# A change to a kernel

A Trainium2 kernel in Tile for eight cores. Each change is traced through the code before it is run; then its result is given, and at the end why.

## The inputs

From the reference program:

~~~python
kernel_name = 'mk_seq_postln_d1_jaxref_r8_33ce8c'
_drawn_inputs = setup_float32
def setup_float32(seed: int=0):
    np.random.seed(seed)
    _w = jnp.asarray
    def _L0_attn_setup():
        import math
        import jax, jax.numpy as jnp
        import numpy as np
        B, C, D = (4, 256, 128)
        DQ = DV = 64
        H = 16
        key = jax.random.key(0)
        kx, kq, kk, kv, kw = jax.random.split(key, 5)
        x = jax.random.normal(kx, (B, C, D), dtype=jnp.float32)
        Q = jax.random.normal(kq, (DQ, D, H), dtype=jnp.float32) / math.sqrt(D)
        K = jax.random.normal(kk, (DQ, D, H), dtype=jnp.float32) / math.sqrt(D)
        V = jax.random.normal(kv, (DV, D, H), dtype=jnp.float32) / math.sqrt(D)
        W = jax.random.normal(kw, (D, DV, H), dtype=jnp.float32) / math.sqrt(DV)
        return {'x': x, 'Q': Q, 'K': K, 'V': V, 'W': W}
    _L0_attn_in = _L0_attn_setup()
    def _L0_ffn_setup():
        import jax, jax.numpy as jnp
        import numpy as np
        TOP_K = 2
        key = jax.random.key(0)
        k1, k2, k3, k4 = jax.random.split(key, 4)
        B, T, D, F, E = (2, 128, 128, 256, 8)
        x = jax.random.normal(k1, (B, T, D), dtype=jnp.float32)
        Wg = jax.random.normal(k2, (D, E), dtype=jnp.float32) * 0.02
        W1 = jax.random.normal(k3, (E, D, F), dtype=jnp.float32) * 0.02
        W2 = jax.random.normal(k4, (E, F, D), dtype=jnp.float32) * 0.02
        return {'x': x, 'Wg': Wg, 'W1': W1, 'W2': W2}
    _L0_ffn_in = _L0_ffn_setup()
    _d = {'L0_attn_x': _L0_attn_in['x'], 'L0_attn_Q': _L0_attn_in['Q'], 'L0_attn_K': _L0_attn_in['K'], 'L0_attn_V': _L0_attn_in['V'], 'L0_attn_W': _L0_attn_in['W'], 'L0_ffn_Wg': _L0_ffn_in['Wg'], 'L0_ffn_W1': _L0_ffn_in['W1'], 'L0_ffn_W2': _L0_ffn_in['W2']}
    _x0 = _d['L0_attn_x']
    _d['L0_attn_x'] = jax.random.normal(jax.random.fold_in(jax.random.key(0), 1), (4, 512, 128), dtype=_x0.dtype)
    del _x0
    return _d
def setup_float32(seed=0):
    import zlib
    import numpy as np
    out = dict(_drawn_inputs(seed))
    spreads = {}
    factors = {'L0_attn_Q': 8.0, 'L0_attn_K': 8.0}
    for name, (base, spread) in spreads.items():
        noise = np.random.default_rng([zlib.crc32(name.encode()), seed]).standard_normal(out[name].shape)
        drawn = base * np.exp(spread * noise) if base else spread * noise
        out[name] = jnp.asarray(drawn.astype(out[name].dtype))
    for name, factor in factors.items():
        out[name] = (out[name] * factor).astype(out[name].dtype)
    return out
def setup_inputs():
    return {k: jnp.asarray(v).astype(jnp.bfloat16) for k, v in setup_float32(0).items()}
~~~

## The kernel

This version passes the check below.

~~~python
from contextlib import ExitStack
from concourse import bass, mybir
from concourse.libnrt import PhysicalAddress, get_dma_mask_from_physical, logical_to_physical_core_id
from concourse.masks import make_identity
BF = mybir.dt.bfloat16
F32 = mybir.dt.float32
I32 = mybir.dt.int32
ACT = mybir.ActivationFunctionType
ALU = mybir.AluOpType
ET = mybir.EngineType
AX = mybir.AxisListType
HD = [p + 4 * j for p in range(4) for j in range(2)]
BASE = (0, 384, 768, 512)
CHIP = [list(range(8))]
def input_shard_spec():
    heads = (None, None, "hbm")
    return {
        "L0_attn_x": (("core_a", "core_b"), None, None),
        "L0_attn_Q": heads,
        "L0_attn_K": heads,
        "L0_attn_V": heads,
    }
def kernel(tc, ins, outs):
    nc = tc.nc
    out = outs[0]
    x, Q, K, V, W = (ins["L0_attn_" + n] for n in "xQKVW")
    Wg, W1, W2 = ins["L0_ffn_Wg"], ins["L0_ffn_W1"], ins["L0_ffn_W2"]
    with (
        tc.sbuf_pool(name="const", bufs=1) as cp,
        tc.sbuf_pool(name="work", bufs=3) as wp,
        tc.psum_pool(name="ps", bufs=5) as pp,
        tc.psum_pool(name="py", bufs=2) as py,
        tc.psum_pool(name="pz", bufs=1) as pz,
        tc.manual_schedule(engines={ET.PE, ET.Activation, ET.DVE, ET.SP, ET.Pool}),
        ExitStack() as stack,
    ):
        Qs = cp.tile([64, 128, 8], BF, name="Qs")
        Ks = cp.tile([64, 128, 8], BF, name="Ks")
        nc.gpsimd.dma_start(out=Ks[:], in_=K[:])
        ident = cp.tile([128, 128], BF, name="ident")
        make_identity(nc, ident[:])
        mask = cp.tile([128, 128], BF, name="mask")
        nc.gpsimd.memset(mask[:], 1.0)
        for odd in range(2):
            half = mask[64 * odd : 64 * odd + 64, :].rearrange("p (a b) -> p a b", a=2)
            nc.gpsimd.affine_select(out=half, in_=half, compare_op=ALU.is_ge, fill=0.0, base=-odd, pattern=[[odd, 2], [1, 64]], channel_multiplier=-1)
        Vs = cp.tile([64, 128, 8], BF, name="Vs")
        Ws = cp.tile([128, 64, 16], BF, name="Ws")
        xs = cp.tile([128, 2, 256], BF, name="xs")
        nc.sync.dma_start(out=xs[:], in_=x[0].rearrange("(kb p two) d -> p kb (two d)", p=128, two=2))
        nc.scalar.dma_start(out=Qs[:], in_=Q[:])
        h_act = nc.scalar.partition_id() % 2
        nc.scalar.preload_act_table_set("natural_log_exp_and_others")
        nc.sync.dma_start(out=Vs[:], in_=V[:])
        nc.sync.dma_start(out=Ws[:], in_=W[:])
        W1s = cp.tile([128, 8, 256], BF, name="W1s")
        W2s = cp.tile([128, 8, 2, 128], BF, name="W2s")
        Wgs = cp.tile([128, 8], BF, name="Wgs")
        nc.gpsimd.dma_start(out=Wgs[:], in_=Wg[:])
        nc.sync.dma_start(out=W1s[:], in_=W1[:].rearrange("e d f -> d e f"))
        nc.sync.dma_start(out=W2s[:], in_=W2[:].rearrange("e (c f) d -> f e c d", c=2))
        warm = cp.tile([128, 512], BF, name="warm")
        nc.vector.memset(warm[:], 0.0)
        h = nc.vector.partition_id() % 2
        eps = cp.tile([128, 1], F32, name="eps")
        nc.gpsimd.memset(eps[:], 1e-5)
        NP = 4
        P = [cp.tile([128, 1280], BF, name=f"P{n}") for n in range(NP)]
        vsb = cp.tile([128, 4, 8, 65], BF, name="vsb")
        nc.gpsimd.memset(vsb[:, :, :, 64:65], 16.0)
        cent = cp.tile([128, 128], BF, name="cent")
        chalf = cp.tile([128, 128], BF, name="chalf")
        never = cp.tile([128, 128], BF, name="never")
        mean = cp.tile([128, 1], BF, name="mean")
        nc.gpsimd.memset(mean[:], 1.0 / 128.0)
        nc.gpsimd.tensor_scalar(cent[:], ident[:], 1.0 / 128.0, None, op0=ALU.subtract)
        nc.gpsimd.tensor_scalar(chalf[:], cent[:], 0.5, None, op0=ALU.mult)
        every2 = [cp.tile([128, 8, 2, 128], BF, name=f"every{n}") for n in range(2)]
        nc.gpsimd.memset(every2[0][:], 0.0)
        Wr = cp.tile([128, 2, 64, 8], BF, name="Wr")
        nc.gpsimd.tensor_copy(Wr[:], Ws[:].rearrange("p v (c h) -> p c v h", c=2))
        theirs = cp.tile([128, 256], BF, name="theirs")
        other = cp.tile([128, 256], BF, name="other")
        yb = [cp.tile([128, 6, 64, 2], BF, name=f"yb{p}") for p in range(3)]
        yb3 = [cp.tile([128, 2, 64, 2], BF, name=f"yb3{mine}") for mine in range(2)]
        xo = cp.tile([128, 2, 128], BF, name="xo")
        oth = [cp.tile([128, 256], BF, name=f"oth{p}") for p in range(4)]
        bads = cp.tile([128, 8], F32, name="bads")
        def flat(ap):
            return ap.rearrange("p a b -> p (a b)")
        def keep_warm(n, tile):
            for _ in range(n):
                nc.tensor.matmul(tile[:, 0:512], lhsT=warm[:, 0:128], rhs=warm[:], start=True, stop=True, skip_group_check=True)
        wz = pz.tile([128, 512], F32, tag="z", name="wz")
        keep_warm(4, wz)
        M = cp.tile([128, 8, 128], BF, name="M")
        def mprep(lo, hi, copy):
            pm = pp.tile([128, 512], F32, tag="ps", name="pm")
            for hd in range(lo, hi):
                j = hd - lo
                nc.tensor.matmul(pm[:, 128 * j : 128 * j + 128], lhsT=Qs[:, :, HD[hd]], rhs=Ks[:, :, HD[hd]], start=True, stop=True)
            copy(flat(M[:, lo:hi, :]), pm[:, 0 : 128 * (hi - lo)])
        xT = cp.tile([128, 4, 128], BF, name="xT")
        def xtrans():
            pt = pp.tile([128, 1024], BF, tag="ps", name="pt")
            pv5 = pt[:, 0:512].rearrange("p (kb kk two q) -> p kb kk two q", kb=2, kk=2, two=2)
            for kb in range(2):
                for two in range(2):
                    nc.tensor.transpose(pv5[:, kb, :, two, :], xs[:, kb, 128 * two : 128 * two + 128], ident[:])
            nc.vector.tensor_copy(flat(xT[:]), pt[:, 0:512])
        def stay(n):
            keep_warm(n, pp.tile([128, 512], F32, tag="ps", name="idle"))
        qs = {}
        def qproj(s):
            q = wp.tile([128, 512], BF, name="q", bufs=4)
            if s == 0:
                for half, copy in ((0, nc.vector.tensor_copy), (1, nc.scalar.copy)):
                    pq = pp.tile([128, 512], F32, tag="ps", name="pq")
                    nc.tensor.matmul(pq[:, 0:256], lhsT=M[:, s, :], rhs=flat(xT[:, 2 * half : 2 * half + 2, :]), start=True, stop=True)
                    copy(q[:, 256 * half : 256 * half + 256], pq[:, 0:256])
            else:
                pq = pp.tile([128, 512], F32, tag="ps", name="pq")
                nc.tensor.matmul(pq[:], lhsT=M[:, s, :], rhs=flat(xT[:]), start=True, stop=True)
                nc.vector.tensor_copy(q[:], pq[:])
            qs[s] = q
        VT = cp.tile([128, 8, 64], BF, name="VT")
        def vtrans():
            pt = pp.tile([128, 1024], BF, tag="ps", name="pt")
            for j in range(8):
                nc.tensor.transpose(pt[:, 64 * j : 64 * j + 64], Vs[:, :, HD[j]], ident[0:64, 0:64])
            nc.vector.tensor_copy(flat(VT[:]), pt[:, 0:512])
        def vproj(k, copy):
            pv = pp.tile([128, 512], F32, tag="ps", name="pv")
            nc.tensor.matmul(pv[:], lhsT=xT[:, k, :], rhs=flat(VT[:]), start=True, stop=True)
            copy(vsb[:, k, :, 0:64], pv[:].rearrange("p (a b) -> p a b", a=8))
        WT = cp.tile([128, 8, 128], BF, name="WT")
        def wtrans(c, pool, tag):
            pt = pool.tile([128, 512], F32, tag=tag, name="pt")
            for j in range(4):
                nc.tensor.matmul(pt[:, 128 * j : 128 * j + 128], lhsT=Wr[:, c].rearrange("p v h -> p (v h)")[:, j::4], rhs=cent[:], start=True, stop=True)
            return lambda: nc.scalar.copy(flat(WT[:, bass.ds(4 * h_act if c == 0 else 4 - 4 * h_act, 4), :]), pt[:])
        SC = 1.0 / 128.0
        def expo(dst, src):
            nc.scalar.activation(dst, src, ACT.Exp, scale=SC)
        def scores(s, between=lambda: None):
            q, Pb = qs.pop(s), P[s % NP]
            last = s == 7
            def hide(block):
                if last:
                    nc.tensor.matmul(block, lhsT=ident[:], rhs=never[:], start=False, stop=True, skip_group_check=True)
            a = pp.tile([128, 512], F32, tag="ps", name="sa")
            nc.tensor.matmul(a[:], lhsT=xT[:, 0, :], rhs=q[:], start=True, stop=True)
            expo(Pb[:, 0:512], a[:])
            nc.gpsimd.tensor_tensor(Pb[:, 0:128], Pb[:, 0:128], mask[:], op=ALU.mult)
            between()
            b = pp.tile([128, 512], F32, tag="ps", name="sb")
            nc.tensor.matmul(b[:, 0:384], lhsT=xT[:, 1, :], rhs=q[:, 128:512], start=True, stop=not last, skip_group_check=True)
            hide(b[:, 0:128])
            nc.tensor.matmul(b[:, 384:512], lhsT=xT[:, 3, :], rhs=q[:, 384:512], start=True, stop=not last, skip_group_check=True)
            hide(b[:, 384:512])
            expo(Pb[:, 512:1024], b[:])
            if not last:
                d = Pb[:, 512:1280].rearrange("p (a c) -> p a c", a=2)[:, :, 0:128]
                nc.gpsimd.tensor_tensor(d, d, mask[:, None, :].to_broadcast([128, 2, 128]), op=ALU.mult)
            c = pp.tile([128, 512], F32, tag="ps", name="sc")
            nc.tensor.matmul(c[:, 0:256], lhsT=xT[:, 2, :], rhs=q[:, 256:512], start=True, stop=not last, skip_group_check=True)
            hide(c[:, 0:128])
            expo(Pb[:, 1024:1280], c[:, 0:256])
            if s < 6:
                nc.gpsimd.tensor_tensor(Pb[:, 1024:1152], Pb[:, 1024:1152], mask[:], op=ALU.mult)
        def last_masks(s):
            nc.vector.tensor_tensor(P[s % NP][:, 1024:1152], P[s % NP][:, 1024:1152], mask[:], op=ALU.mult)
        rec = cp.tile([128, 8, 4, 1], F32, name="rec")
        yT = cp.tile([128, 8, 256], BF, name="yT")
        def pv(s):
            Pb = P[s % NP]
            y = pp.tile([128, 512], F32, tag="ps", name="y") if s == 7 else py.tile([128, 512], F32, tag="y", name="y")
            yr = y[:, 0:260].rearrange("p (a b) -> p a b", a=4)
            first = True
            for k in (0, 1, 3, 2):
                for t in [*range(k + 1, 4), k]:
                    o = BASE[k] + 128 * t
                    nc.tensor.matmul(yr[:, t, :], lhsT=Pb[:, o : o + 128], rhs=vsb[:, k, s, :], start=first, stop=True, skip_group_check=True)
                    first = False
            yr_of[s] = yr
        yr_of = {}
        def normal(s):
            yr, p, j = yr_of.pop(s), s // 2, s % 2
            nc.vector.reciprocal(rec[:, s], yr[:, :, 64:65])
            nc.vector.tensor_tensor(yb[p][:, bass.ds(2 - 2 * h, 4), :, j], yr[:, :, 0:64], rec[:, s].to_broadcast([128, 4, 64]), op=ALU.mult)
        def invert(s, mine):
            nc.vector.reciprocal(rec[:, s, 2 * mine : 2 * mine + 2], yr_of[s][:, bass.ds(2 * h if mine else 2 - 2 * h, 2), 64:65])
        def normal_half(s, mine):
            nc.vector.tensor_tensor(yb3[mine][:, :, :, s % 2], yr_of[s][:, bass.ds(2 * h if mine else 2 - 2 * h, 2), 0:64], rec[:, s, 2 * mine : 2 * mine + 2].to_broadcast([128, 2, 64]), op=ALU.mult)
        def own(p):
            return flat2(yb[p][:, 2:4] if p < 3 else yb3[1][:])
        def flat2(ap):
            return ap.rearrange("p t v j -> p (t v j)")
        def send_heads(ps):
            for arm in tc.SwitchCoreId([ET.Pool], n=128):
                peer = logical_to_physical_core_id(arm.logical ^ 1, arm.node_id_4)
                pa = PhysicalAddress.from_phys(peer, node_id=arm.node_id_4)
                to = 4 - 4 * (arm.logical % 2)
                for p in ps:
                    cc.remote_dma(oth[p][:], flat2(yb[p][:, to : to + 2] if p < 3 else yb3[0][:]), remote_sem=cc.sems[8 + p // 3], pid=pa.pnc, routing_id=pa.rid, dma_engine_mask=get_dma_mask_from_physical(int(arm) % 128, peer))
            for p in ps:
                if p > 1:
                    cc.wait_inc(cc.sems[6 + p], 16 if p > 2 else 48, acquire=[o[:] for o in oth[0 if p == 2 else p : p + 1]])
        def ytrans(srcs):
            pt = pp.tile([128, 1024], BF, tag="ps", name="pt")
            for i, src in enumerate(srcs):
                for t in range(2):
                    nc.tensor.transpose(pt[:, 256 * i + 128 * t : 256 * i + 128 * t + 128], src[:, 128 * t : 128 * t + 128], ident[:])
            return pt
        def ycopy(copy, slot, n, pt):
            copy(flat(yT[:, slot : slot + n, :]), pt[:, 0 : 256 * n])
        def zacc(slots, start=False):
            for i in slots:
                for t in range(2):
                    nc.tensor.matmul(zT[t], lhsT=WT[:, i, :], rhs=yT[:, i, 128 * t : 128 * t + 128], start=start, stop=True, skip_group_check=True)
                start = False
        ok = cp.tile([128, 32], F32, name="ok")
        bad = cp.tile([128, 1], F32, name="bad")
        flag = cp.tile([1, 1], F32, name="flag")
        flagi = cp.tile([1, 1], I32, name="flagi")
        def in_range():
            recf = rec[:].rearrange("p a b c -> p (a b c)")
            nc.vector.tensor_scalar(ok[:], recf, 1e28, None, op0=ALU.is_lt)
            nc.vector.scalar_tensor_tensor(ok[:], recf, 1e-28, ok[:], op0=ALU.is_gt, op1=ALU.mult, accum_out=bad[:])
        def send_flag():
            nc.vector.tensor_scalar(bad[:], bad[:], 31.5, None, op0=ALU.is_lt)
            cc.remote_dma_broadcast_einops(bads[:], bad[:], remote_sem=cc.sems[4], repeat="R p f -> S p (R f)")
        def gather_flag():
            cc.wait_inc(cc.sems[4], 16, acquire=[bads[:]])
            nc.gpsimd.tensor_reduce(flag[:], bads[:], axis=AX.XYZWC, op=ALU.max)
            nc.gpsimd.tensor_copy(flagi[:], flag[:])
        cc = stack.enter_context(tc.collective(replica_groups=CHIP, shared_outs=[t[:] for t in (bads, other, *oth, *every2)], sems=10))
        xtrans()
        keep_warm(1, wz)
        mprep(0, 2, nc.scalar.copy)
        keep_warm(1, wz)
        qproj(0)
        qproj(1)
        scores(0)
        mprep(2, 6, nc.vector.tensor_copy)
        vtrans()
        scores(1)
        nc.gpsimd.tensor_scalar(never[:], mask[:], 1.0, 1e30, op0=ALU.subtract, op1=ALU.mult)
        qproj(2)
        vproj(0, nc.scalar.copy)
        qproj(3)
        vproj(1, nc.vector.tensor_copy)
        scores(2)
        vproj(2, nc.scalar.copy)
        vproj(3, nc.vector.tensor_copy)
        mprep(6, 8, nc.vector.tensor_copy)
        scores(3)
        wtrans(0, pp, "ps")()
        nc.scalar.copy(xo[:], xT[:, bass.ds(2 * h_act, 2), :])
        qproj(4)
        pv(0)
        normal(0)
        qproj(5)
        pv(1)
        normal(1)
        scores(4)
        pv(2)
        normal(2)
        qproj(6)
        scores(5)
        pv(3)
        normal(3)
        qproj(7)
        ycopy(nc.vector.tensor_copy, 0, 1, ytrans([own(0)]))
        send_heads([0, 1])
        scores(6)
        pv(4)
        normal(4)
        scores(7, lambda: pv(5))
        last_masks(6)
        normal(5)
        pv(6)
        invert(6, 0)
        normal_half(6, 0)
        invert(6, 1)
        ycopy(nc.vector.tensor_copy, 1, 1, ytrans([own(1)]))
        wcopy1 = wtrans(1, pz, "z")
        pv(7)
        wcopy1()
        invert(7, 0)
        normal_half(7, 0)
        send_heads([2, 3])
        invert(7, 1)
        normal_half(6, 1)
        normal_half(7, 1)
        zT = [pool.tile([128, 512], F32, tag=tag, name="zT")[:, 0:128] for pool, tag in ((pz, "z"), (py, "y"))]
        pt2 = ytrans([own(2)])
        pt01 = ytrans([oth[p][:] for p in range(2)])
        pt6 = ytrans([oth[2][:]])
        ycopy(nc.scalar.copy, 2, 1, pt2)
        ycopy(nc.scalar.copy, 6, 1, pt6)
        ycopy(nc.scalar.copy, 4, 2, pt01)
        zacc([1], start=True)
        zacc([0])
        for t in range(2):
            nc.tensor.matmul(zT[t], lhsT=cent[:], rhs=xo[:, t, :], start=False, stop=True, skip_group_check=True)
        zacc([2])
        ycopy(nc.vector.tensor_copy, 3, 1, ytrans([own(3)]))
        zacc([6])
        def by_halves():
            nc.vector.tensor_copy(theirs[:], zT[:, bass.ds(256 - 256 * h, 256)])
            for arm in tc.SwitchCoreId([ET.Pool], n=128):
                peer = logical_to_physical_core_id(arm.logical ^ 1, arm.node_id_4)
                pa = PhysicalAddress.from_phys(peer, node_id=arm.node_id_4)
                cc.remote_dma(other[:], theirs[:], remote_sem=cc.sems[3], pid=pa.pnc, routing_id=pa.rid, dma_engine_mask=get_dma_mask_from_physical(int(arm) % 128, peer))
            cc.wait_inc(cc.sems[3], 16, acquire=[other[:]])
            nc.vector.tensor_tensor(zb[:], zT[:, bass.ds(256 * h, 256)], other[:], op=ALU.add)
        zb = cp.tile([128, 256], BF, name="zb")
        def finish(first):
            n = 0 if first else 1
            every = every2[n]
            s_o = cc.sems[5 * n : 5 * n + 3]
            hs, hT, yos, prods = {}, {}, {}, {}
            def ffn1(e):
                hs[e] = pp.tile([128, 512], F32, tag="ps", name="ph")
                for c in range(2):
                    nc.tensor.matmul(hs[e][:, 256 * c : 256 * c + 256], lhsT=W1s[:, e, 128 * c : 128 * c + 128], rhs=zb[:], start=True, stop=True, skip_group_check=True)
            sq = cp.tile([128, 256], BF, name="sq")
            if first:
                halves = [slice(128 * t, 128 * t + 128) for t in range(2)]
                copies = (nc.vector.tensor_copy, nc.scalar.copy)
                for t in range(2):
                    pt = pp.tile([128, 1024], BF, tag="ps", name="pt")
                    nc.tensor.transpose(pt[:, 0:128], oth[3][:, halves[t]], ident[:])
                    copies[t](yT[:, 7, halves[t]], pt[:, 0:128])
                in_range()
                zacc([4, 5, 3])
                for t in range(2):
                    nc.tensor.matmul(zT[t], lhsT=WT[:, 7, :], rhs=yT[:, 7, halves[t]], start=False, stop=True, skip_group_check=True)
                    copies[t](zb[:, halves[t]], zT[t])
                send_flag()
                nc.vector.tensor_tensor(sq[:, halves[0]], zb[:, halves[0]], zb[:, halves[0]], op=ALU.mult)
                nc.scalar.activation(sq[:, halves[1]], zT[1], ACT.Square)
            else:
                nc.scalar.activation(sq[:], zb[:], ACT.Square)
            zy = [py.tile([128, 512], F32, tag="y", name=f"zy{t}") for t in range(2)]
            z = [zy[t][:, 0:128] for t in range(2)]
            lg = zy[1][:, 256:272].rearrange("p (a b) -> p a b", a=2)
            vz = pz.tile([128, 512], F32, tag="z", name="vz")
            var = vz[:, 0:2].rearrange("p (a b) -> p a b", a=2)
            def bytoken(dst, src, rhs, start, ts=(0, 1)):
                for t in ts:
                    nc.tensor.matmul(dst[t], lhsT=src[:, 128 * t : 128 * t + 128], rhs=rhs, start=start[t], stop=True, skip_group_check=True)
            rs1 = cp.tile([128, 2, 1], F32, name="rs1")
            eps2 = cp.tile([128, 2, 1], F32, name="eps2")
            mx = cp.tile([128, 2, 8], F32, name="mx")
            ex = cp.tile([128, 2, 8], F32, name="ex")
            sm = cp.tile([128, 2, 1], F32, name="sm")
            cmb = cp.tile([128, 2, 8], F32, name="cmb")
            norm = cp.tile([128, 2, 128], BF, name="norm")
            def relu(e, part=slice(0, 512), act=False):
                if e not in hT:
                    hT[e] = wp.tile([128, 2, 256], BF, name="hT", bufs=5)
                if act:
                    nc.scalar.activation(flat(hT[e][:])[:, part], hs[e][:, part], ACT.Relu)
                else:
                    nc.vector.tensor_scalar(flat(hT[e][:])[:, part], hs[e][:, part], 0.0, None, op0=ALU.max)
            def ffn2(e):
                yo = pz.tile([128, 512], F32, tag="z", name="yo") if e % 3 == 1 else pp.tile([128, 512], F32, tag="ps", name="yo")
                for t in range(2):
                    for c in range(2):
                        nc.tensor.matmul(yo[:, 128 * t : 128 * t + 128], lhsT=hT[e][:, c, 128 * t : 128 * t + 128], rhs=W2s[:, e, c, :], start=c == 0, stop=c == 1)
                yos[e] = yo[:, 0:256].rearrange("p (a b) -> p a b", a=2)
            def weigh(e):
                prods[e] = wp.tile([128, 2, 128], BF, name="prod", bufs=8)
                for t in [range(2)] if e < 7 else [range(0, 1), range(1, 2)]:
                    t = slice(t.start, t.stop)
                    nc.vector.tensor_tensor(prods[e][:, t, :], yos[e][:, t, :], cmb[:, t, e : e + 1].to_broadcast([128, t.stop - t.start, 128]), op=ALU.mult)
            def pair(e):
                two = wp.tile([128, 2, 128], BF, name="two")
                nc.gpsimd.tensor_tensor(two[:], prods[e][:], prods[e + 1][:], op=ALU.add)
                prods[e + 1] = two
            def add(e):
                for t in range(2):
                    nc.tensor.matmul(z[t], lhsT=norm[:, t, :], rhs=prods[e][:, t, :], start=False, stop=True, skip_group_check=True)
            bytoken([lg[:, t, :] for t in range(2)], zb, Wgs[:], (True, False))
            ffn1(0)
            bytoken([var[:, t, :] for t in range(2)], sq, mean[:], (True, False))
            for e in range(1, 5):
                ffn1(e)
            bytoken(z, zb, ident[:], (True, False), (0,))
            for t in range(2):
                nc.vector.max(mx[:, t, :], lg[:, t, :])
            nc.vector.tensor_tensor(ex[:], lg, mx[:, :, 0:1].to_broadcast([128, 2, 8]), op=ALU.subtract)
            nc.scalar.activation(rs1[:], var, ACT.Ln, bias=eps[:])
            nc.scalar.activation(eps2[:], var, ACT.Copy, bias=1e-10, scale=1e-5)
            nc.scalar.activation(rs1[:], rs1[:], ACT.Exp, scale=-0.5)
            relu(0, slice(0, 512))
            relu(1, act=True)
            nc.vector.tensor_tensor(ex[:], ex[:], rs1[:].to_broadcast([128, 2, 8]), op=ALU.mult)
            nc.scalar.activation(ex[:], ex[:], ACT.Exp)
            relu(2, slice(0, 256))
            for t in range(2):
                nc.vector.scalar_tensor_tensor(cmb[:, t, :], lg[:, t, :], mx[:, t, 1:2], ex[:, t, :], op0=ALU.is_ge, op1=ALU.mult, accum_out=sm[:, t, :])
            relu(2, slice(256, 512))
            nc.vector.reciprocal(sm[:], sm[:])
            for t in range(2):
                nc.gpsimd.tensor_scalar(norm[:, t, :], ident[:], sm[:, t, :], None, op0=ALU.mult)
            for e in range(8):
                if e >= 3:
                    relu(e, act=True)
                ffn2(e)
                if 0 < e < 4:
                    ffn1(e + 4)
                if e == 5:
                    bytoken(z, zb, ident[:], (True, False), (1,))
                if e == 6:
                    prods[e] = wp.tile([128, 2, 128], BF, name="prod", bufs=8)
                    late = lambda: [nc.scalar.activation(prods[6][:, t, :], yos[6][:, t, :], ACT.Copy, scale=cmb[:, t, 6:7]) for t in range(2)]
                elif e == 7:
                    late()
                    weigh(e)
                else:
                    weigh(e)
                if e in (1, 3):
                    pair(e - 1)
                if first and e == 7:
                    gather_flag()
            for e in (4, 5, 1, 6, 3, 7):
                add(e)
            st2 = cp.tile([128, 2, 6], F32, name="st2")
            mv2 = cp.tile([128, 2, 2], F32, name="mv2")
            rs2 = cp.tile([128, 2, 1], F32, name="rs2")
            o = cp.tile([128, 2, 128], BF, name="o")
            zc = cp.tile([128, 2, 128], BF, name="zc")
            for t in range(2):
                nc.vector.bn_stats(st2[:, t, :], z[t])
            for t in range(2):
                nc.vector.bn_aggr(mv2[:, t, :], st2[:, t, :])
                nc.scalar.activation(rs2[:, t, :], mv2[:, t, 1:2], ACT.Ln, bias=eps2[:, t, :])
            for t in range(2):
                nc.scalar.activation(rs2[:, t, :], rs2[:, t, :], ACT.Exp, scale=-0.5)
            for t in range(2):
                nc.vector.tensor_scalar(zc[:, t, :], z[t], mv2[:, t, 0:1], None, op0=ALU.subtract)
            for t in range(2):
                nc.vector.tensor_scalar(o[:, t, :], zc[:, t, :], rs2[:, t, :], None, op0=ALU.mult)
            for arm in tc.SwitchCoreId([ET.Pool], n=128):
                rank = arm.logical % 8
                cores = [logical_to_physical_core_id(arm.logical - rank + r, arm.node_id_4) for r in range(8)]
                pa = PhysicalAddress.from_phys(cores[0], node_id=arm.node_id_4)
                masks = [get_dma_mask_from_physical(c, cores[0]) for c in cores]
                for t in range(2):
                    for two in range(2):
                        cc.remote_dma(every[64 * t : 64 * t + 64, rank, two, :], o[64 * two : 64 * two + 64, t, :], remote_sem=s_o[2 if rank < 2 else t], pid=pa.pnc, routing_id=pa.rid, dma_engine_mask=masks[rank])
                if rank == 0:
                    engines = [bin(m).count("1") for m in masks]
                    cc.wait_inc(s_o[2], 4 * sum(engines[:2]), acquire=[every[:, 0:2]])
                    for t in range(2):
                        cc.wait_inc(s_o[t], 2 * sum(engines[2:]), acquire=[every[64 * t : 64 * t + 64, 2:8]])
            nc.scalar.dma_start(
                out=out[0].rearrange("(h tq two) d -> tq h (two d)", h=2, two=2),
                in_=every[:, 0:2].rearrange("q r two d -> q r (two d)"))
            for t in range(2):
                eng = nc.gpsimd if t == 0 else nc.sync
                eng.dma_start(
                    out=out[1:4].rearrange("b (h t q two) d -> t q (b h) (two d)", h=2, t=2, two=2)[t],
                    in_=every[64 * t : 64 * t + 64, 2:8].rearrange("q r two d -> q r (two d)"))
        def subtracting():
            big = cp.tile([128, 896], F32, name="big")
            sf = cp.tile([128, 512], F32, name="sf")
            ef = cp.tile([128, 512], BF, name="ef")
            eTf = cp.tile([128, 512], BF, name="eTf")
            qf = cp.tile([128, 128], BF, name="qf")
            col = cp.tile([128, 4], F32, name="col")
            ybf = cp.tile([128, 64, 2], BF, name="ybf")
            nc.gpsimd.memset(every2[1][:], 0.0)
            nc.gpsimd.memset(big[:, 0:384], 0.0)
            nc.gpsimd.memset(big[:, 512:896], -1e30)
            pt = pp.tile([128, 1024], BF, tag="ps", name="pt")
            nc.tensor.transpose(pt[:, 0:128], mask[:], ident[:])
            nc.vector.tensor_scalar(big[:, 384:512], pt[:, 0:128], 1e30, 1e30, op0=ALU.mult, op1=ALU.subtract)
            with tc.For_i(0, 16, 1) as pt_i:
                p, t = pt_i // 4, pt_i % 4
                for j in range(2):
                    pq = pp.tile([128, 512], F32, tag="ps", name="pq")
                    nc.tensor.matmul(pq[:, 0:128], lhsT=M[:, bass.ds(2 * p + j, 1), :].rearrange("p o d -> p (o d)"), rhs=xT[:, bass.ds(t, 1), :].rearrange("p o d -> p (o d)"), start=True, stop=True)
                    nc.vector.tensor_copy(qf[:], pq[:, 0:128])
                    a = pp.tile([128, 512], F32, tag="ps", name="sa")
                    nc.tensor.matmul(a[:], lhsT=qf[:], rhs=flat(xT[:]), start=True, stop=True)
                    nc.vector.tensor_tensor(sf[:], a[:], big[:, bass.ds(384 - 128 * t, 512)], op=ALU.add)
                    nc.vector.reduce_max(col[:, 0:1], sf[:], axis=AX.X)
                    nc.vector.tensor_scalar(col[:, 1:2], col[:, 0:1], -SC, None, op0=ALU.mult)
                    nc.scalar.activation(ef[:], sf[:], ACT.Exp, bias=col[:, 1:2], scale=SC, accum_out=col[:, 2:3])
                    pt = pp.tile([128, 1024], BF, tag="ps", name="pt")
                    for k in range(4):
                        nc.tensor.transpose(pt[:, 128 * k : 128 * k + 128], ef[:, 128 * k : 128 * k + 128], ident[:])
                    nc.vector.tensor_copy(eTf[:], pt[:, 0:512])
                    y = py.tile([128, 512], F32, tag="y", name="y")
                    for k in range(4):
                        nc.tensor.matmul(y[:, 0:64], lhsT=eTf[:, 128 * k : 128 * k + 128], rhs=vsb[:, k, bass.ds(2 * p + j, 1), 0:64].rearrange("p o d -> p (o d)"), start=k == 0, stop=k == 3)
                    nc.vector.reciprocal(col[:, 3:4], col[:, 2:3])
                    nc.vector.tensor_scalar(ybf[:, :, j], y[:, 0:64], col[:, 3:4], 1.0 / 16.0, op0=ALU.mult, op1=ALU.mult)
                pt = pp.tile([128, 1024], BF, tag="ps", name="pt")
                nc.tensor.transpose(pt[:, 0:128], flat(ybf[:]), ident[:])
                nc.vector.tensor_copy(flat(yT[:])[:, bass.ds(512 * p + 128 * t, 128)], pt[:, 0:128])
        finish(True)
        redo = nc.values_load(flagi[0:1, 0:1], min_val=0, max_val=1)
        with tc.If(redo != 0, preferred_fallthrough_block=False):
            subtracting()
            zT = pz.tile([128, 512], F32, tag="z", name="zT")
            for p in range(4):
                nc.tensor.matmul(zT[:], lhsT=WT[:, p, :], rhs=flat(yT[:])[:, 512 * p : 512 * p + 512], start=p == 0, stop=True, skip_group_check=True)
            nc.tensor.matmul(zT[:], lhsT=chalf[:], rhs=flat(xT[:]), start=False, stop=True, skip_group_check=True)
            by_halves()
            finish(False)
~~~

## The check

Each version is built for the chip and then run in the instruction-level simulator with its race detector on. The run must end, and the outputs must be finite and agree with the reference within bounds. A version can fail by a data race, a semaphore race, a deadlock, NaN or inf, wrong values, a read of memory that it has not written, or a refusal by the build. The simulator fills memory that was never written with NaN and refuses most reads of bytes that still belong to an earlier tile. Tile gives a tile its slot at its first write; tiles of one tag take their slots in the order in which the code first writes them, while other ready work may be reordered; a deadlock over slots is found when the kernel is built.

## Change 1, to the kernel above

~~~diff
--- before.py
+++ after.py
@@ -228,7 +228,7 @@
             nc.vector.tensor_scalar(ok[:], recf, 1e28, None, op0=ALU.is_lt)
             nc.vector.scalar_tensor_tensor(ok[:], recf, 1e-28, ok[:], op0=ALU.is_gt, op1=ALU.mult, accum_out=bad[:])
         def send_flag():
-            nc.vector.tensor_scalar(bad[:], bad[:], 31.5, None, op0=ALU.is_lt)
+            nc.gpsimd.tensor_scalar(bad[:], bad[:], 31.5, None, op0=ALU.is_gt)
             cc.remote_dma_broadcast_einops(bads[:], bad[:], remote_sem=cc.sems[4], repeat="R p f -> S p (R f)")
         def gather_flag():
             cc.wait_inc(cc.sems[4], 16, acquire=[bads[:]])
@@ -290,6 +290,7 @@
         invert(7, 0)
         normal_half(7, 0)
         send_heads([2, 3])
+        nc.gpsimd.memset(every2[1][:], 0.0)
         invert(7, 1)
         normal_half(6, 1)
         normal_half(7, 1)
@@ -473,7 +474,6 @@
             qf = cp.tile([128, 128], BF, name="qf")
             col = cp.tile([128, 4], F32, name="col")
             ybf = cp.tile([128, 64, 2], BF, name="ybf")
-            nc.gpsimd.memset(every2[1][:], 0.0)
             nc.gpsimd.memset(big[:, 0:384], 0.0)
             nc.gpsimd.memset(big[:, 512:896], -1e30)
             pt = pp.tile([128, 1024], BF, tag="ps", name="pt")
~~~

### Trace

1. Hunks.
 - `send_flag`: the in-place comparison on `bad` [128,1] F32 moves from DVE to Pool, and `is_lt` becomes `is_gt`.
 - After `send_heads([2, 3])`: a new Pool memset of `every2[1]` ([128, 8, 2, 128] BF).
 - `subtracting()`: that same memset is removed.
 - No tag, bank or semaphore index changes.

2. What does the flag hold? `rec` has 8·4·1 = 32 values per partition. `in_range` sums 32 products of (rec<1e28) and (rec>1e-28) into `bad`. With Q and K scaled by 8 each, a raw score has a spread near 512, or about 4 after `SC = 1.0 / 128.0`. Exponentials of tens at most keep rec well inside the limits, so `bad` is 32. The old test 32<31.5 gave 0. The new one gives 1, and the max over `bads` is 1 on every core. `redo` is 1, so the body of `tc.If(redo != 0, ...)` now runs everywhere. All cores take the same branch, since each reduces the same eight columns of `bads`; no core skips a send that another awaits.

3. Is the new comparison legal? Pool reads and writes SBUF, and `bad` is SBUF F32. Its writer is the `accum_out` on DVE, a cross-engine edge that is tracked automatically. The broadcast then depends on the Pool write.

4. Can a remote write reach core 0's `every2[1]` before core 0's memset? Core 5 sends there only in `finish(False)`, after `cc.wait_inc(cc.sems[4], 16, acquire=[bads[:]])`. That total needs core 0's flag DMA, which waits on core 0's Pool `tensor_scalar`. The Trainium skill (GPSIMD Engine Reference) warns that consecutive Pool instructions are no barrier between Q7 cores. Here, however, the comparison spans 128 partitions, so all eight cores take part, each after its own share of the memset, and its completion needs all eight. The memset precedes the flag. In the old position it followed the flag and had no such edge.

5. Does Pool stall? The memset follows the waits on `cc.sems[8]` (48) and `cc.sems[9]` (16), whose senders p=0,1,2 and p=3 all precede those waits on each core. Pool then waits for `in_range`, which needs `oth[3]`, already received. No cycle appears.

6. The fallback is now live. Mask: `big` has 0 in 0:384, the diagonal in 384:512 and -1e30 in 512:896. Slice start is 384−128t: t=0 reads 384:896, t=1 reads 256:768, t=3 reads 0:512. Block t always meets the diagonal. `mask` is [key, query], so its transpose gives [query, key]; allowed entries are 1e30−1e30 = 0.

7. Loop trips. pt_i=0: p=0, t=0, heads 0 and 1 of `M` and `vsb`, yT columns 0:128. pt_i=6: p=1, t=2, columns 768:896. pt_i=15: p=3, t=3, heads 6 and 7, columns 1920:2048. `M` as stationary operand gives K·Q·x per query, and `qf` against `xT` gives [query, key], as the mask expects. The row maximum is subtracted before the Exp, so the sum is at least about 1 and the reciprocal is finite. The factor 1/16 matches the 16.0 column of the main path.

8. Projection. For h=0, c=0 goes to WT 0:4; for h=1, c=1 goes to 4−4 = 0. Slots 0..3 are always the core's own heads, and `WT[:, p, :]` uses them. `chalf` adds half of the residual on each core, and the two halves meet in `by_halves`. h=0 keeps columns 0:256 and sends 256:512; h=1 does the reverse. The partial crosses in bf16, a small rounding.

9. Semaphores in the branch: `cc.sems[3]` for `other`, and `cc.sems[5:8]` for the second `finish`. Earlier use is 0,1,2,4,8,9. No counter is reused. `other` has no earlier reader.

10. Is `every2[1]` complete when read? Core 0 receives ranks 0..7, both `two` and both t; the waits cover 0:2 and 2:8. Other cores read the memset zeros. Both come before the second output DMAs.

11. Do the second writes to `out` follow the first? Both rounds use the same queues, and the Trainium skill (DMA: Bandwidth & Descriptors) says queue order is not completion order. The wait must come from dependency tracking on the DRAM output. This stays the open risk.

12. PSUM: `zT` takes the single "z" slot after the last `yo` (e=7) is read by `weigh`. The next `vz` is written after `sq`, hence after `zb` and the last read of `zT`. The slot turns over without a cycle.

13. Weighing: the inverted flag forces the recomputation, whose arithmetic traces as right on these inputs. The riskiest new access is the moved memset against remote writes, closed by the wait on `cc.sems[4]` through the Pool comparison. The output rewrite is the residual doubt. The forecast is a pass.

Verdict before the run: it passes the check (chance of passing: 72 in 100).

### Result

The version passed the check.

## Why change 1 passed

A near version failed with a data race:

~~~text
concourse.bass_interp.WorkerRaceCondition: Worker process crashed during simulation: 1 (exit code 1)
Worker 1 raised bass_rust.RaceCondition: Multi-core race on every1_159: prior op issued by core 0, current op issued by core 2 (detected on core 0)
WRITE(every1_159) without proper synchronization with prior op WRITE(every1_159) which is core 0 Pool instruction #49, but this WRITE is only synchronized with core 0 Pool instructions through #41.
Prior Instruction I-1828 :  PL Memset out=[dt.bfloat16@every1_159_set:[[2048, 128], [1, 2048]]] mode=Const constant=0  layer=timed_kernel
[cut]
~~~

From that version to this one:

~~~diff
--- before.py
+++ after.py
@@ -229,5 +229,5 @@
             nc.vector.scalar_tensor_tensor(ok[:], recf, 1e-28, ok[:], op0=ALU.is_gt, op1=ALU.mult, accum_out=bad[:])
         def send_flag():
-            nc.vector.tensor_scalar(bad[:], bad[:], 31.5, None, op0=ALU.is_gt)
+            nc.gpsimd.tensor_scalar(bad[:], bad[:], 31.5, None, op0=ALU.is_gt)
             cc.remote_dma_broadcast_einops(bads[:], bad[:], remote_sem=cc.sems[4], repeat="R p f -> S p (R f)")
         def gather_flag():
@@ -291,4 +291,5 @@
         normal_half(7, 0)
         send_heads([2, 3])
+        nc.gpsimd.memset(every2[1][:], 0.0)
         invert(7, 1)
         normal_half(6, 1)
@@ -474,5 +475,4 @@
             col = cp.tile([128, 4], F32, name="col")
             ybf = cp.tile([128, 64, 2], BF, name="ybf")
-            nc.gpsimd.memset(every2[1][:], 0.0)
             nc.gpsimd.memset(big[:, 0:384], 0.0)
             nc.gpsimd.memset(big[:, 512:896], -1e30)
~~~

The riskiest access is core 0's memset of `every2[1]` against the pushes that the other cores make into it in `finish(False)`. A peer enters that branch only after its `flagi` is reduced from `bads`, and `acquire=[bads[:]]` makes that read wait for the flag pushes of all cores, core 0's included. Ordering then depends on the memset coming before core 0's flag push.

Now `nc.gpsimd.memset(every2[1][:], 0.0)` precedes, on the Pool queue, the `nc.gpsimd.tensor_scalar` that writes `bad`, and the broadcast reads `bad`. That comparison covers 128 partitions from start 0, so each Q7 core reaches it after its own memset share, and by the GPSIMD page it completes only when all eight are done.

The near version had the memset inside `subtracting()`, after the flag, with the comparison on DVE. Its message fits that order: core 2's write was synchronized with core 0 Pool instructions only through #41, while the memset was #49. Likely #41 is the last Pool instruction known complete at the flag push; the message does not name it. Each edit alone is not run. The rule, that a remote write must be synchronized with the earlier local initial write of the same buffer, comes from the message; that the flag push carries this order here is read from the code. The starting kernel has the late memset too, but its flag is 0 on these inputs, so the branch never runs.

On a chip. No chip run of this version is shown, and a pass in the simulator leaves that open.

The trace in hindsight. The forecast was right. Step 4 decided it: memset, Pool comparison, flag push, peer's branch.

Step 5 is false twice. "the memset follows the waits on `cc.sems[8]` (48) and `cc.sems[9]` (16)": `cc.wait_inc` executes nothing here and holds later accesses of the `oth` buffers, not this memset. "already received": since nothing was waited for, `oth[3]` may still be in flight. `in_range` reads only `rec`, but it does need `oth[3]` by queue order, because on DVE it stands behind the copy of the transposed first half of `oth[3]`.

Step 2's "Exponentials of tens at most" holds when tens are the arguments, not the values: with a spread of 4, four spreads give e^16, about 9 million, far inside 1e28. The sum of 32 and the flag of 1 recount correctly.

Step 11 rested on dependency tracking on the DRAM output; the run met no race there, in the simulator only.

To carry over. When a buffer that peers write is initialised near a flag that lets them start writing, check that the initialising write is ordered before the send of that flag; on Pool an instruction over the same partitions, feeding the send, can carry its completion, as here.
